# A change to a kernel

A Trainium2 kernel in Tile for eight cores. Each change is traced through the code before it is run; then its result is given, and at the end why.

## The inputs

From the reference program:

~~~python
kernel_name = 'mk_flamingo_gated_d1_seqx_r2_539c44'
~~~

The reference program's inputs, by name, type and shape, before any split over the cores:

~~~text
x: bfloat16 [16, 256, 2048]
ctx_4096: bfloat16 [16, 256, 2048]
g_xattn: bfloat16 [1]
g_ffn: bfloat16 [1]
L0_xattn_Wq: bfloat16 [256, 256]
L0_xattn_bq: bfloat16 [256]
L0_xattn_Wk: bfloat16 [256, 256]
L0_xattn_bk: bfloat16 [256]
L0_xattn_Wv: bfloat16 [256, 256]
L0_xattn_bv: bfloat16 [256]
L0_xattn_Wo: bfloat16 [256, 256]
L0_xattn_bo: bfloat16 [256]
L0_ffn_router_weight: bfloat16 [64, 2048]
L0_ffn_router_bias: bfloat16 [64]
L0_ffn_expert_bias: bfloat16 [64, 2048]
~~~

## The kernel

This version passes the check below.

~~~python
from concourse import mybir
import concourse.bass as bass
import concourse.tile as tile
from concourse.libnrt import logical_to_physical_core_id
from concourse.masks import make_identity
from concourse.replica_groups import CoreAddress, get_dma_mask_from_physical
BF = mybir.dt.bfloat16
F32 = mybir.dt.float32
ENG = mybir.EngineType
ALU = mybir.AluOpType
ACT = mybir.ActivationFunctionType
C, T, E, NB = 256, 2048, 64, 2
HD = 32
QW, KW = 49, 64
NW = 42
NP = NW // 2
GRP = ((0, 5), (5, 4), (9, 4), (13, 4), (17, 4))
PADK = QW * (NW - 1) + KW
PADQ = QW * NW
EPS = 1e-5
def input_shard_spec():
    b = (("core_a", "core_b", "hbm"), None, None)
    return {"x": b, "ctx_4096": b}
def route(arm):
    n4 = int(arm) // 128
    base = arm.logical - arm.logical % 8
    p0 = logical_to_physical_core_id(base, n4)
    t = CoreAddress.from_physical(p0)
    return t.pnc, t.rid, get_dma_mask_from_physical(int(arm) % 128, p0)
def kernel(tc, ins, outs):
    nc = tc.nc
    out = outs[0]
    x_d, c_d = ins["x"], ins["ctx_4096"]
    wd = {k: ins["L0_xattn_W" + k] for k in "qkvo"}
    bd = {k: ins["L0_xattn_b" + k] for k in "qkvo"}
    const = tc.alloc_tile_pool(name="const", bufs=1)
    work = tc.alloc_tile_pool(name="work", bufs=1)
    psum = tc.alloc_tile_pool(name="psum", bufs=1, space=bass.MemoryType.PSUM)
    def g_bank(shape, dt=F32):
        return psum.tile(shape, dt, name="g", bufs=2)
    land = [[const.tile([128, T], BF, name=f"land{s}_{r}")[:] if s >= 2 else nc.dram_tensor(f"land{s}_{r}", (128, T), BF, kind="Internal")[:, :]
             for r in range(1, 8)] for s in range(2 * NB)]
    ident = const.tile([128, 128], BF, name="ident")
    make_identity(nc, ident[:])
    xs, cs = [], []
    for b in range(NB):
        xs.append(const.tile([128, 2, T], BF, name=f"x{b}"))
        cs.append(const.tile([128, 2, PADK], BF, name=f"ctx{b}"))
    wraw = {}
    for k in "kvqo":
        wraw[k] = const.tile([128, 2, C], BF, name="wraw" + k)
        nc.scalar.dma_start(out=wraw[k][:], in_=wd[k][:, :].rearrange("(t p) c -> p t c", p=128))
    def load(dst, src, b, off):
        for h in range(2):
            nc.sync.dma_start(out=dst[b][:, h, off:off + T], in_=src[b, h * 128:(h + 1) * 128, :])
    load(cs, c_d, 0, 8)
    load(xs, x_d, 0, 0)
    rw = const.tile([E, T], BF, name="rw")
    nc.sync.dma_start(out=rw[:], in_=ins["L0_ffn_router_weight"][:, :])
    load(cs, c_d, 1, 8)
    load(xs, x_d, 1, 0)
    eb = const.tile([E + 1, T], BF, name="eb")
    nc.sync.dma_start(out=eb[0:E, :], in_=ins["L0_ffn_expert_bias"][:, :])
    brow = const.tile([8, 128], BF, name="brow")
    for i, k in enumerate("qkvo"):
        nc.gpsimd.dma_start(out=brow[2 * i:2 * i + 2, :], in_=bd[k][:].rearrange("(t p) -> t p", p=128))
    bvr = const.tile([1, C], BF, name="bvr")
    nc.gpsimd.dma_start(out=bvr[:], in_=bd["v"][:].unsqueeze(0))
    gg = const.tile([128, 2], BF, name="gg")
    nc.gpsimd.dma_start(out=gg[:, 0:1], in_=ins["g_xattn"][:].partition_broadcast(128))
    nc.gpsimd.dma_start(out=gg[:, 1:2], in_=ins["g_ffn"][:].partition_broadcast(128))
    rbb = const.tile([128, E], BF, name="rbb")
    nc.gpsimd.dma_start(out=rbb[:], in_=ins["L0_ffn_router_bias"][:].partition_broadcast(128))
    for ct in cs:
        nc.vector.memset(ct[:, :, 0:8], 0.0)
        nc.vector.memset(ct[:, :, 8 + T:PADK], 0.0)
    band = const.tile([128, QW], BF, name="band")
    nc.gpsimd.memset(band[:], 1.0)
    for g in range(2):
        sl = band[g * KW:(g + 1) * KW, :]
        nc.gpsimd.affine_select(out=sl, in_=sl, pattern=[[-1, QW]], base=0, channel_multiplier=1, compare_op=ALU.is_ge, fill=0.0)
        nc.gpsimd.affine_select(out=sl, in_=sl, pattern=[[1, QW]], base=15, channel_multiplier=-1, compare_op=ALU.is_ge, fill=0.0)
    ones = const.tile([128, HD], BF, name="ones")
    nc.vector.memset(ones[:], 1.0)
    onef = const.tile([128, 128], BF, name="onef")
    nc.vector.memset(onef[:], 1.0)
    mhalf = const.tile([128, 2], F32, name="mhalf")
    nc.vector.memset(mhalf[:], -0.5)
    padi = const.tile([1, 2, KW], BF, name="padi")
    nc.vector.memset(padi[:], 0.0)
    nc.vector.memset(padi[:, 0, 0:8], 1.0)
    nc.vector.memset(padi[:, 1, 8 + T - QW * (NW - 1):KW], 1.0)
    nc.vector.memset(eb[E:E + 1, :], 1.0)
    acc = const.tile([128, NB, len(GRP), 5], F32, name="acc")
    wT = {}
    def transpose_w(k):
        ps = g_bank([128, 2, C], BF)
        for ot in range(2):
            for ct in range(2):
                nc.tensor.transpose(ps[:, ct, ot * 128:(ot + 1) * 128], wraw[k][:, ot, ct * 128:(ct + 1) * 128], ident[:])
        return ps
    for k in "kvq":
        ps = transpose_w(k)
        wT[k] = const.tile([128, 2, C], BF, name="wT" + k)
        nc.vector.tensor_copy(wT[k][:], ps[:])
    ps = g_bank([128, 8], BF)
    nc.tensor.transpose(ps[:], brow[:], ident[0:8, 0:8])
    bcol = const.tile([128, 4, 2], BF, name="bcol")
    nc.vector.tensor_copy(bcol[:], ps[:].rearrange("p (k t) -> p k t", t=2))
    bias = const.tile([128, 4, 2], F32, name="bias")
    nc.vector.tensor_copy(bias[:], bcol[:])
    nbv = const.tile([1, C], BF, name="nbv")
    nc.vector.tensor_scalar(out=nbv[:], in0=bvr[:], scalar1=-1.0, scalar2=None, op0=ALU.mult)
    tg = const.tile([128, 2], F32, name="tg")
    nc.scalar.activation(tg[:], gg[:], ACT.Tanh)
    def late_consts():
        ps = transpose_w("o")
        wT["o"] = const.tile([128, 2, C], BF, name="wTo")
        nc.vector.tensor_scalar(out=wT["o"][:], in0=ps[:], scalar1=tg[:, 0:1], scalar2=None, op0=ALU.mult)
        ps = g_bank([128, 2])
        for ot in range(2):
            for ct in range(2):
                nc.tensor.matmul(ps[:, ot:ot + 1], lhsT=wT["o"][:, ct, ot * 128:(ot + 1) * 128], rhs=bcol[:, 2, ct:ct + 1], start=ct == 0, stop=ct == 1)
        bo2 = const.tile([128, 2], F32, name="bo2")
        nc.vector.scalar_tensor_tensor(out=bo2[:], in0=bias[:, 3, :], scalar=tg[:, 0:1], in1=ps[:], op0=ALU.mult, op1=ALU.add)
        wrT = const.tile([128, 16, E], BF, name="wrT")
        ps = g_bank([128, 16, E], BF)
        for j in range(16):
            nc.tensor.transpose(ps[:, j, :], rw[:, j * 128:(j + 1) * 128], ident[0:E, 0:E])
        nc.vector.tensor_copy(wrT[:], ps[:])
        sumw = const.tile([128, E], F32, name="sumw")
        ps = g_bank([128, E])
        for j in range(16):
            nc.tensor.matmul(ps[:], lhsT=onef[:], rhs=wrT[:, j, :], start=j == 0, stop=j == 15)
        nc.vector.tensor_copy(sumw[:], ps[:])
        return bo2, wrT, sumw
    def stats(src, ct, mv):
        st = work.tile([128, 4, 6], F32, name="st", bufs=2)
        for j in range(4):
            nc.vector.bn_stats(out=st[:, j, :], in_=src[:, ct, j * 512:(j + 1) * 512])
        nc.vector.bn_aggr(out=mv[:, ct, :], in_=st[:])
    def rstd_of(mv):
        r = work.tile([128, 2], F32, name="rstd", bufs=4)
        nc.vector.tensor_scalar(out=r[:], in0=mv[:, :, 1], scalar1=EPS, scalar2=None, op0=ALU.add)
        nc.gpsimd.tensor_tensor(out=r[:], in0=r[:], in1=mhalf[:], op=ALU.pow)
        return r
    def proj(b):
        ct_, x_ = cs[b], xs[b]
        kp = work.tile([128, 2, PADK], BF, name="kp", bufs=2)
        nc.gpsimd.memset(kp[:, :, 0:8], 0.0)
        nc.gpsimd.memset(kp[:, :, 8 + T:PADK], 0.0)
        for ot in range(2):
            for j in range(4):
                ps = g_bank([128, 512])
                for ct in range(2):
                    nc.tensor.matmul(ps[:], lhsT=wT["k"][:, ct, ot * 128:(ot + 1) * 128], rhs=ct_[:, ct, 8 + j * 512:8 + (j + 1) * 512], start=ct == 0, stop=ct == 1)
                nc.scalar.activation(kp[:, ot, 8 + j * 512:8 + (j + 1) * 512], ps[:], ACT.Identity, bias=bias[:, 1, ot:ot + 1])
        mv = work.tile([128, 2, 2], F32, name="mv1", bufs=2)
        for ct in range(2):
            stats(x_, ct, mv)
        r = rstd_of(mv)
        wqs = work.tile([128, 2, C], BF, name="wqs", bufs=2)
        mhl = work.tile([128, 2, 2], BF, name="mhl", bufs=2)
        for ct in range(2):
            nc.vector.tensor_scalar(out=wqs[:, ct, :], in0=wT["q"][:, ct, :], scalar1=r[:, ct:ct + 1], scalar2=None, op0=ALU.mult)
        nc.vector.tensor_copy(mhl[:, :, 0], mv[:, :, 0])
        nc.vector.tensor_tensor(out=mhl[:, :, 1], in0=mv[:, :, 0], in1=mhl[:, :, 0], op=ALU.subtract)
        ps = g_bank([128, 2, 2])
        for ot in range(2):
            for ct in range(2):
                nc.tensor.matmul(ps[:, ot, :], lhsT=wqs[:, ct, ot * 128:(ot + 1) * 128], rhs=mhl[:, ct, :], start=ct == 0, stop=ct == 1)
        qb = work.tile([128, 2], F32, name="qb", bufs=2)
        nc.vector.tensor_tensor(out=qb[:], in0=bias[:, 0, :], in1=ps[:, :, 0], op=ALU.subtract)
        nc.vector.tensor_tensor(out=qb[:], in0=qb[:], in1=ps[:, :, 1], op=ALU.subtract)
        vp = work.tile([128, NP, C], BF, name="vp", bufs=2)
        for i0 in range(0, NP, 2):
            n = min(2, NP - i0)
            ps = g_bank([128, 2, C])
            for i in range(n):
                p = i0 + i
                pad = {0: 0, NP - 1: 1}.get(p)
                for ct in range(2):
                    for g in range(2):
                        t0 = (2 * p + g) * QW
                        nc.tensor.matmul(ps[g * KW:(g + 1) * KW, i, :], lhsT=ct_[:, ct, t0:t0 + KW], rhs=wT["v"][:, ct, :], start=ct == 0, stop=ct == 1 and (pad is None or pad != g),
                                         tile_position=(0, g * KW))
                if pad is not None:
                    nc.tensor.matmul(ps[pad * KW:(pad + 1) * KW, i, :], lhsT=padi[:, pad, :], rhs=nbv[:], start=False, stop=True, tile_position=(0, pad * KW))
            nc.scalar.copy(vp[:, i0:i0 + n, :], ps[:, 0:n, :])
        qp = work.tile([128, 2, PADQ], BF, name="qp", bufs=2)
        nc.gpsimd.memset(qp[:, :, T:PADQ], 0.0)
        for ot in range(2):
            for j in range(4):
                ps = g_bank([128, 512])
                for ct in range(2):
                    nc.tensor.matmul(ps[:], lhsT=wqs[:, ct, ot * 128:(ot + 1) * 128], rhs=x_[:, ct, j * 512:(j + 1) * 512], start=ct == 0, stop=ct == 1)
                nc.vector.tensor_scalar(out=qp[:, ot, j * 512:(j + 1) * 512], in0=ps[:], scalar1=qb[:, ot:ot + 1], scalar2=None, op0=ALU.add)
        return kp, vp, qp
    def attn(b, kp, vp, qp):
        for k, (p0, n_) in enumerate(GRP):
            n = n_ * QW
            P = []
            for r in range(4):
                s = psum.tile([128, 512], F32, name="s", bufs=2)
                for hh in range(2):
                    for i in range(n_):
                        for g in range(2):
                            w = 2 * (p0 + i) + g
                            nc.tensor.matmul(s[g * KW:(g + 1) * KW, hh * n + i * QW:hh * n + (i + 1) * QW], lhsT=kp[r * HD:(r + 1) * HD, hh, w * QW:w * QW + KW],
                                             rhs=qp[r * HD:(r + 1) * HD, hh, w * QW:(w + 1) * QW], start=True, stop=True, tile_position=(r * HD, g * KW))
                p = work.tile([128, 2 * n], BF, name="p", bufs=8)
                nc.scalar.activation(p[:], s[:, 0:2 * n], ACT.Exp, scale=HD ** -0.5, accum_out=acc[:, b, k, r:r + 1])
                pv = p[:].rearrange("p (w q) -> p w q", q=QW)
                nc.gpsimd.tensor_tensor(out=pv, in0=pv, in1=band[:].unsqueeze(1).to_broadcast([128, 2 * n_, QW]), op=ALU.mult)
                P.append(p)
            d = psum.tile([128, 2, 512], F32, name="o", bufs=2)
            for r in range(4):
                for g in range(2):
                    nc.tensor.matmul(d[r * HD:(r + 1) * HD, g, 0:2 * n], lhsT=ones[g * KW:(g + 1) * KW, :], rhs=P[r][g * KW:(g + 1) * KW, :],
                                     start=True, stop=True, tile_position=(g * KW, r * HD))
            rec = work.tile([128, 2, 2 * n], F32, name="rec", bufs=2)
            nc.scalar.activation(rec[:], d[:, :, 0:2 * n], ACT.Ln)
            nc.scalar.activation(rec[:], rec[:], ACT.Exp, scale=-1.0, accum_out=acc[:, b, k, 4:5])
            o = psum.tile([128, 2, 512], F32, name="o", bufs=2)
            for i in range(n_):
                for hh in range(2):
                    for r in range(4):
                        h = 4 * hh + r
                        for g in range(2):
                            nc.tensor.matmul(o[r * HD:(r + 1) * HD, g, hh * n + i * QW:hh * n + (i + 1) * QW], lhsT=vp[g * KW:(g + 1) * KW, p0 + i, h * HD:(h + 1) * HD],
                                             rhs=P[r][g * KW:(g + 1) * KW, hh * n + i * QW:hh * n + (i + 1) * QW], start=True, stop=True, tile_position=(g * KW, r * HD))
            for g in range(2):
                dst = qp[:, :, 2 * p0 * QW:2 * (p0 + n_) * QW].rearrange("p h (i g q) -> p h g i q", g=2, q=QW)[:, :, g]
                nc.vector.tensor_tensor(out=dst, in0=o[:, g, 0:2 * n].rearrange("p (h i q) -> p h i q", h=2, q=QW),
                                        in1=rec[:, g, :].rearrange("p (h i q) -> p h i q", h=2, q=QW), op=ALU.mult)
        return qp
    def ffn(b, ao, bo2, wrT, sumw):
        x_ = xs[b]
        mv = work.tile([128, 2, 2], F32, name="mv2", bufs=2)
        x2T = work.tile([128, 16, C], BF, name="x2T")
        for j in range(4):
            for ot in range(2):
                ps = g_bank([128, 512])
                for ct in range(2):
                    nc.tensor.matmul(ps[:], lhsT=wT["o"][:, ct, ot * 128:(ot + 1) * 128], rhs=ao[:, ct, j * 512:(j + 1) * 512], start=ct == 0, stop=False)
                nc.tensor.matmul(ps[:], lhsT=ident[:], rhs=x_[:, ot, j * 512:(j + 1) * 512], start=False, stop=True)
                nc.scalar.activation(x_[:, ot, j * 512:(j + 1) * 512], ps[:], ACT.Identity, bias=bo2[:, ot:ot + 1])
            ps = g_bank([128, 4, C], BF)
            for i in range(4):
                for ot in range(2):
                    nc.tensor.transpose(ps[:, i, ot * 128:(ot + 1) * 128], x_[:, ot, (4 * j + i) * 128:(4 * j + i + 1) * 128], ident[:])
            nc.vector.tensor_copy(x2T[:, 4 * j:4 * j + 4, :], ps[:])
        for ot in range(2):
            stats(x_, ot, mv)
        r = rstd_of(mv)
        nm = work.tile([128, 2], F32, name="nm", bufs=2)
        nc.vector.tensor_scalar(out=nm[:], in0=mv[:, :, 0], scalar1=-1.0, scalar2=None, op0=ALU.mult)
        for ot in range(2):
            ps = g_bank([128, E])
            for j in range(16):
                nc.tensor.matmul(ps[:], lhsT=x2T[:, j, ot * 128:(ot + 1) * 128], rhs=wrT[:, j, :], start=j == 0, stop=j == 15)
            l = work.tile([128, E], F32, name="l", bufs=2)
            nc.vector.scalar_tensor_tensor(out=l[:], in0=sumw[:], scalar=nm[:, ot:ot + 1], in1=ps[:], op0=ALU.mult, op1=ALU.add)
            nc.vector.scalar_tensor_tensor(out=l[:], in0=l[:], scalar=r[:, ot:ot + 1], in1=rbb[:], op0=ALU.mult, op1=ALU.add)
            m8 = work.tile([128, 8], F32, name="m8", bufs=2)
            nc.vector.max(m8[:], l[:])
            nmx = work.tile([128, 1], F32, name="nmx", bufs=2)
            nc.vector.tensor_scalar(out=nmx[:], in0=m8[:, 0:1], scalar1=-1.0, scalar2=None, op0=ALU.mult)
            e = work.tile([128, E], F32, name="e", bufs=2)
            se = work.tile([128, 1], F32, name="se", bufs=2)
            nc.scalar.activation(e[:], l[:], ACT.Exp, bias=nmx[:], accum_out=se[:])
            lr = work.tile([128, E], F32, name="lr", bufs=2)
            nc.vector.match_replace(out=lr[:], in_to_replace=m8[:], in_values=l[:], imm_value=-3e38)
            sw = work.tile([128, 1], F32, name="sw", bufs=2)
            nc.vector.scalar_tensor_tensor(out=e[:], in0=lr[:], scalar=-2e38, in1=e[:], op0=ALU.is_le, op1=ALU.mult, accum_out=sw[:])
            cc_ = work.tile([128, 4], F32, name="cc_", bufs=2)
            nc.vector.reciprocal(cc_[:, 0:1], se[:])
            nc.vector.tensor_tensor(out=cc_[:, 0:1], in0=cc_[:, 0:1], in1=tg[:, 1:2], op=ALU.mult)
            wdn = work.tile([128, E + 1], BF, name="wdn", bufs=2)
            nc.vector.tensor_scalar(out=wdn[:, 0:E], in0=e[:], scalar1=cc_[:, 0:1], scalar2=None, op0=ALU.mult)
            nc.vector.tensor_scalar(out=cc_[:, 1:2], in0=sw[:], scalar1=cc_[:, 0:1], scalar2=r[:, ot:ot + 1], op0=ALU.mult, op1=ALU.mult)
            nc.vector.tensor_scalar(out=cc_[:, 2:3], in0=cc_[:, 1:2], scalar1=1.0, scalar2=None, op0=ALU.add)
            nc.vector.tensor_tensor(out=wdn[:, E:E + 1], in0=cc_[:, 1:2], in1=nm[:, ot:ot + 1], op=ALU.mult)
            ps = g_bank([E + 1, 128], BF)
            nc.tensor.transpose(ps[:], wdn[:], ident[:])
            wdT = work.tile([E + 1, 128], BF, name="wdT", bufs=2)
            nc.vector.tensor_copy(wdT[:], ps[:])
            for j in range(4):
                ps = g_bank([128, 512])
                nc.tensor.matmul(ps[:], lhsT=wdT[:], rhs=eb[:, j * 512:(j + 1) * 512], start=True, stop=True)
                sl = x_[:, ot, j * 512:(j + 1) * 512]
                nc.vector.scalar_tensor_tensor(out=sl, in0=sl, scalar=cc_[:, 2:3], in1=ps[:], op0=ALU.mult, op1=ALU.add)
    with tc.collective(replica_groups=[list(range(8))], shared_outs=[l for ls in land for l in ls], sems=2 * NB * 7) as cc:
        nxt = proj(0)
        bo2, wrT, sumw = late_consts()
        for b in range(NB):
            ao = attn(b, *nxt)
            if b + 1 < NB:
                nxt = proj(b + 1)
            ffn(b, ao, bo2, wrT, sumw)
            for h in range(2):
                s = 2 * b + h
                for arm in tc.SwitchCoreId([ENG.Pool, ENG.SP], n=256):
                    rank = arm.logical % 8
                    if rank == 0:
                        if s == 0:
                            cc.wait_entry_barrier(synchronizes=[])
                        nc.sync.dma_start(out=out[b, h * 128:(h + 1) * 128, :], in_=xs[b][:, h, :])
                        for r in range(1, 8):
                            cc.wait_inc(cc.sems[s * 7 + r - 1], 16 if r < 4 else 8, acquire=[land[s][r - 1]])
                            nc.sync.dma_start(out=out[2 * r + b, h * 128:(h + 1) * 128, :], in_=land[s][r - 1])
                    else:
                        pid, rid, mask = route(arm)
                        cc.remote_dma(land[s][rank - 1], xs[b][:, h, :], remote_sem=cc.sems[s * 7 + rank - 1], pid=pid, routing_id=rid, dma_engine_mask=mask)
    psum.release()
    work.release()
    const.release()
~~~

## The check

Each version is built for the chip and then run in the instruction-level simulator with its race detector on. The run must end, and the outputs must be finite and agree with the reference within bounds. A version can fail by a data race, a semaphore race, a deadlock, NaN or inf, wrong values, a read of memory that it has not written, or a refusal by the build. The simulator fills memory that was never written with NaN and refuses most reads of bytes that still belong to an earlier tile. Tile gives a tile its slot at its first write; tiles of one tag take their slots in the order in which the code first writes them, while other ready work may be reordered; a deadlock over slots is found when the kernel is built.

## Change 1, to the kernel above

~~~diff
--- before.py
+++ after.py
@@ -18,6 +18,7 @@
 PADK = QW * (NW - 1) + KW
 PADQ = QW * NW
 EPS = 1e-5
+DOWN = 2.0 ** -27
 def input_shard_spec():
     b = (("core_a", "core_b", "hbm"), None, None)
     return {"x": b, "ctx_4096": b}
@@ -49,20 +50,31 @@
     wraw = {}
     for k in "kvqo":
         wraw[k] = const.tile([128, 2, C], BF, name="wraw" + k)
-        nc.scalar.dma_start(out=wraw[k][:], in_=wd[k][:, :].rearrange("(t p) c -> p t c", p=128))
-    def load(dst, src, b, off):
-        for h in range(2):
-            nc.sync.dma_start(out=dst[b][:, h, off:off + T], in_=src[b, h * 128:(h + 1) * 128, :])
-    load(cs, c_d, 0, 8)
-    load(xs, x_d, 0, 0)
+    def load_w(eng, k):
+        eng.dma_start(out=wraw[k][:], in_=wd[k][:, :].rearrange("(t p) c -> p t c", p=128))
+    def load(dst, src, b, off, h):
+        nc.sync.dma_start(out=dst[b][:, h, off:off + T], in_=src[b, h * 128:(h + 1) * 128, :])
+    warm = const.tile([1, 1], F32, name="warm")
+    nc.vector.memset(warm[:], 0.0)
+    load_w(nc.scalar, "k")
+    load(cs, c_d, 0, 8, 0)
+    load(cs, c_d, 0, 8, 1)
+    load_w(nc.scalar, "v")
+    nc.scalar.activation(warm[:], warm[:], ACT.Exp)
+    load(xs, x_d, 0, 0, 0)
+    load_w(nc.sync, "q")
+    load(xs, x_d, 0, 0, 1)
     rw = const.tile([E, T], BF, name="rw")
+    eb = const.tile([E + 1, T], BF, name="eb")
+    for h in range(2):
+        load(cs, c_d, 1, 8, h)
+    load_w(nc.sync, "o")
     nc.sync.dma_start(out=rw[:], in_=ins["L0_ffn_router_weight"][:, :])
-    load(cs, c_d, 1, 8)
-    load(xs, x_d, 1, 0)
-    eb = const.tile([E + 1, T], BF, name="eb")
+    for h in range(2):
+        load(xs, x_d, 1, 0, h)
     nc.sync.dma_start(out=eb[0:E, :], in_=ins["L0_ffn_expert_bias"][:, :])
     brow = const.tile([8, 128], BF, name="brow")
-    for i, k in enumerate("qkvo"):
+    for i, k in ((1, "k"), (2, "v"), (0, "q"), (3, "o")):
         nc.gpsimd.dma_start(out=brow[2 * i:2 * i + 2, :], in_=bd[k][:].rearrange("(t p) -> t p", p=128))
     bvr = const.tile([1, C], BF, name="bvr")
     nc.gpsimd.dma_start(out=bvr[:], in_=bd["v"][:].unsqueeze(0))
@@ -80,8 +92,15 @@
         sl = band[g * KW:(g + 1) * KW, :]
         nc.gpsimd.affine_select(out=sl, in_=sl, pattern=[[-1, QW]], base=0, channel_multiplier=1, compare_op=ALU.is_ge, fill=0.0)
         nc.gpsimd.affine_select(out=sl, in_=sl, pattern=[[1, QW]], base=15, channel_multiplier=-1, compare_op=ALU.is_ge, fill=0.0)
-    ones = const.tile([128, HD], BF, name="ones")
-    nc.vector.memset(ones[:], 1.0)
+    sel = const.tile([128, 11, 32], BF, name="sel")
+    nc.vector.memset(sel[:], 0.0)
+    nc.vector.memset(sel[:].rearrange("p a b -> p (a b)")[:, 0:320:33], DOWN)
+    nc.vector.memset(sel[:, 10, 0:1], DOWN)
+    nc.vector.memset(sel[:, 10, 10:32], DOWN)
+    nc.vector.memset(sel[:, 0, 8:32], DOWN)
+    rsel = const.tile([128, 10, 4, 32], BF, name="rsel")
+    nc.gpsimd.memset(rsel[:], 0.0)
+    nc.gpsimd.affine_select(out=rsel[:], in_=rsel[:], pattern=[[-1, 10], [-32, 4], [0, 32]], base=0, channel_multiplier=1, compare_op=ALU.not_equal, fill=1.0)
     onef = const.tile([128, 128], BF, name="onef")
     nc.vector.memset(onef[:], 1.0)
     mhalf = const.tile([128, 2], F32, name="mhalf")
@@ -90,8 +109,6 @@
     nc.vector.memset(padi[:], 0.0)
     nc.vector.memset(padi[:, 0, 0:8], 1.0)
     nc.vector.memset(padi[:, 1, 8 + T - QW * (NW - 1):KW], 1.0)
-    nc.vector.memset(eb[E:E + 1, :], 1.0)
-    acc = const.tile([128, NB, len(GRP), 5], F32, name="acc")
     wT = {}
     def transpose_w(k):
         ps = g_bank([128, 2, C], BF)
@@ -102,7 +119,7 @@
     for k in "kvq":
         ps = transpose_w(k)
         wT[k] = const.tile([128, 2, C], BF, name="wT" + k)
-        nc.vector.tensor_copy(wT[k][:], ps[:])
+        nc.scalar.copy(wT[k][:], ps[:])
     ps = g_bank([128, 8], BF)
     nc.tensor.transpose(ps[:], brow[:], ident[0:8, 0:8])
     bcol = const.tile([128, 4, 2], BF, name="bcol")
@@ -113,16 +130,20 @@
     nc.vector.tensor_scalar(out=nbv[:], in0=bvr[:], scalar1=-1.0, scalar2=None, op0=ALU.mult)
     tg = const.tile([128, 2], F32, name="tg")
     nc.scalar.activation(tg[:], gg[:], ACT.Tanh)
+    tgd = const.tile([128, 1], F32, name="tgd")
+    nc.vector.tensor_scalar(out=tgd[:], in0=tg[:, 0:1], scalar1=DOWN, scalar2=None, op0=ALU.mult)
     def late_consts():
+        nc.vector.memset(eb[E:E + 1, :], 1.0)
         ps = transpose_w("o")
         wT["o"] = const.tile([128, 2, C], BF, name="wTo")
-        nc.vector.tensor_scalar(out=wT["o"][:], in0=ps[:], scalar1=tg[:, 0:1], scalar2=None, op0=ALU.mult)
+        nc.vector.tensor_scalar(out=wT["o"][:], in0=ps[:], scalar1=tgd[:], scalar2=None, op0=ALU.mult)
         ps = g_bank([128, 2])
         for ot in range(2):
             for ct in range(2):
                 nc.tensor.matmul(ps[:, ot:ot + 1], lhsT=wT["o"][:, ct, ot * 128:(ot + 1) * 128], rhs=bcol[:, 2, ct:ct + 1], start=ct == 0, stop=ct == 1)
         bo2 = const.tile([128, 2], F32, name="bo2")
-        nc.vector.scalar_tensor_tensor(out=bo2[:], in0=bias[:, 3, :], scalar=tg[:, 0:1], in1=ps[:], op0=ALU.mult, op1=ALU.add)
+        nc.vector.tensor_scalar(out=bo2[:], in0=ps[:], scalar1=1.0 / DOWN, scalar2=None, op0=ALU.mult)
+        nc.vector.scalar_tensor_tensor(out=bo2[:], in0=bias[:, 3, :], scalar=tg[:, 0:1], in1=bo2[:], op0=ALU.mult, op1=ALU.add)
         wrT = const.tile([128, 16, E], BF, name="wrT")
         ps = g_bank([128, 16, E], BF)
         for j in range(16):
@@ -209,18 +230,18 @@
                             nc.tensor.matmul(s[g * KW:(g + 1) * KW, hh * n + i * QW:hh * n + (i + 1) * QW], lhsT=kp[r * HD:(r + 1) * HD, hh, w * QW:w * QW + KW],
                                              rhs=qp[r * HD:(r + 1) * HD, hh, w * QW:(w + 1) * QW], start=True, stop=True, tile_position=(r * HD, g * KW))
                 p = work.tile([128, 2 * n], BF, name="p", bufs=8)
-                nc.scalar.activation(p[:], s[:, 0:2 * n], ACT.Exp, scale=HD ** -0.5, accum_out=acc[:, b, k, r:r + 1])
+                nc.scalar.activation(p[:], s[:, 0:2 * n], ACT.Exp, scale=HD ** -0.5)
                 pv = p[:].rearrange("p (w q) -> p w q", q=QW)
                 nc.gpsimd.tensor_tensor(out=pv, in0=pv, in1=band[:].unsqueeze(1).to_broadcast([128, 2 * n_, QW]), op=ALU.mult)
                 P.append(p)
             d = psum.tile([128, 2, 512], F32, name="o", bufs=2)
-            for r in range(4):
-                for g in range(2):
-                    nc.tensor.matmul(d[r * HD:(r + 1) * HD, g, 0:2 * n], lhsT=ones[g * KW:(g + 1) * KW, :], rhs=P[r][g * KW:(g + 1) * KW, :],
-                                     start=True, stop=True, tile_position=(g * KW, r * HD))
-            rec = work.tile([128, 2, 2 * n], F32, name="rec", bufs=2)
-            nc.scalar.activation(rec[:], d[:, :, 0:2 * n], ACT.Ln)
-            nc.scalar.activation(rec[:], rec[:], ACT.Exp, scale=-1.0, accum_out=acc[:, b, k, 4:5])
+            for m in range(2 * n_):
+                for r in range(4):
+                    for g in range(2):
+                        nc.tensor.matmul(d[r * HD:(r + 1) * HD, g, 0:QW], lhsT=sel[g * KW:(g + 1) * KW, 10 if m == 0 and n_ == 5 else m, :],
+                                         rhs=P[r][g * KW:(g + 1) * KW, m * QW:(m + 1) * QW], start=m == 0, stop=m == 2 * n_ - 1, tile_position=(g * KW, r * HD))
+            rec = work.tile([128, 2, QW], BF, name="rec", bufs=2)
+            nc.vector.reciprocal(rec[:], d[:, :, 0:QW])
             o = psum.tile([128, 2, 512], F32, name="o", bufs=2)
             for i in range(n_):
                 for hh in range(2):
@@ -229,10 +250,15 @@
                         for g in range(2):
                             nc.tensor.matmul(o[r * HD:(r + 1) * HD, g, hh * n + i * QW:hh * n + (i + 1) * QW], lhsT=vp[g * KW:(g + 1) * KW, p0 + i, h * HD:(h + 1) * HD],
                                              rhs=P[r][g * KW:(g + 1) * KW, hh * n + i * QW:hh * n + (i + 1) * QW], start=True, stop=True, tile_position=(g * KW, r * HD))
+            t0, t1 = 2 * p0 * QW, 2 * (p0 + n_) * QW
             for g in range(2):
-                dst = qp[:, :, 2 * p0 * QW:2 * (p0 + n_) * QW].rearrange("p h (i g q) -> p h g i q", g=2, q=QW)[:, :, g]
-                nc.vector.tensor_tensor(out=dst, in0=o[:, g, 0:2 * n].rearrange("p (h i q) -> p h i q", h=2, q=QW),
-                                        in1=rec[:, g, :].rearrange("p (h i q) -> p h i q", h=2, q=QW), op=ALU.mult)
+                dst = qp[:, :, t0:t1].rearrange("p h (i g q) -> p h g i q", g=2, q=QW)[:, :, g]
+                nc.scalar.copy(dst, o[:, g, 0:2 * n].rearrange("p (h i q) -> p h i q", h=2, q=QW))
+            rp = psum.tile([128, 2, 512], F32, name="o", bufs=2)
+            for m in range(2 * n_):
+                hh, i = divmod(m, n_)
+                nc.tensor.matmul(rp[:, hh, i * 2 * QW:(i + 1) * 2 * QW], lhsT=rsel[:, m].rearrange("p r c -> p (r c)"), rhs=rec[:].rearrange("p g q -> p (g q)"), start=True, stop=True)
+            nc.vector.tensor_tensor(out=qp[:, :, t0:t1], in0=qp[:, :, t0:t1], in1=rp[:, :, 0:2 * n], op=ALU.mult)
         return qp
     def ffn(b, ao, bo2, wrT, sumw):
         x_ = xs[b]
~~~

### Trace

1. Hunks in the diff's order.
- `DOWN = 2.0 ** -27` is a new constant.
- Loads: `load_w` puts "k" and "v" on the Scalar queue and "q" and "o" on the Sync queue. `load` takes `h`. A new `warm` tile [1,1] appears, and the `brow` loop is reordered.
- `ones` becomes `sel` [128,11,32] and `rsel` [128,10,4,32].
- The memset of `eb[E:E+1]` moves into `late_consts`, and `acc` is removed.
- The `wT` copies for "kvq" go to the scalar engine.
- `tgd` is added, `wT["o"]` is scaled by it, and `bo2` takes two instructions.
- `attn`: Exp loses `accum_out`, `d` shrinks to 49 columns with an accumulation over `m`, `rec` becomes bf16 [128,2,49], `o` is copied raw into `qp`, and a third "o"-tagged tile `rp` multiplies `qp`.

2. Loads. Does each raw weight and input half still arrive?
- `load_w` is called for k, v, q, o, each into its own `wraw` tile.
- `load` is called for cs0 h=0,1, xs0 h=0,1, and cs1 and xs1 in loops. That makes all eight halves.
- `rw` and `eb[0:E]` are still loaded.
- Every destination is a `const` tile of its own name, so reordering the queue reuses no slot.
- `warm` is memset before the in-place Exp and nothing reads it later.

3. Does `brow` keep its rows? The pairs (1,k), (2,v), (0,q), (3,o) write rows 2:4, 4:6, 0:2 and 6:8. After the transpose, `bcol` index 0 is q, 1 is k, 2 is v and 3 is o. The readers are `bias[:, 1]` for k, `bias[:, 0]` for q, `bcol[:, 2]` for v and `bias[:, 3]` for o, so they agree.

4. Who writes row 64 of `eb` before its read? `late_consts()` runs ahead of the batch loop. The reader `rhs=eb[:, j * 512:(j + 1) * 512]` is in `ffn`, traced later. The DMA covers partitions 0..63 and the memset covers partition 64, so the two writes are disjoint. Both precede the read in trace order.

5. `sel` by hand. Flattened, 0:320:33 gives 0, 33, 66, ..., 297, which is (a,b)=(0,0),(1,1),...,(9,9).
- Slice 10 gets column 0 and columns 10..31.
- Slice 0 additionally gets columns 8..31.
- For n_=5, m=0 uses slice 10 and m=1..9 use their diagonals. Rows 0..9 hold the ten sums and rows 10..31 repeat sum 0.
- For n_=4, m=0 uses slice 0, so rows 0 and 8..31 are filled, and m=1..7 fill rows 1..7.
- No row of any quadrant stays zero. This matters because `reciprocal` of zero gives inf, and inf times a zero of `rsel` gives NaN.

6. Does the accumulation in `d` clear another group's bits? The output is `d[r * HD:(r + 1) * HD, g, 0:QW]`, with 2 KiB per g, so g selects the bank and r the quadrant. `start=m == 0` occurs once per (r,g). The Trainium skill (PSUM page) gives the zero region as one bank times the written quadrants, so the eight groups are independent although interleaved. Row tile g*64 always writes bank g, so two different row tiles never share a bank.

7. Do the `P` columns agree? `P` was filled at hh*n+i*49 with n=n_*49. The new read is m*49. With m=hh*n_+i this is the same column. For n_=5, m=7 (hh=1, i=2) both give 343. The last is m=9: 441..489 of 490.

8. `rsel`. The select value is k − m − 32r. `not_equal` keeps the zero and fills 1.0 where k=32r+m. Partition k=32r+m of `rec` holds head r+4hh, window pair i. Output partition 32r+c therefore receives exactly that row for every c. The lhsT is [128,128], the rhs is [128,98] bf16, and both lie in SBUF.

9. Placement in `rp`. m goes to bank hh, columns i*98..i*98+97, inner order g then q. The `qp` column is t0+(2i+g)*49+q, and `rp[:, :, 0:2 * n]` uses the same order. The largest column is 489, inside 512. Could repeated `start=True` in one bank lose data? The skill's PSUM page says it clears bits and not data. The columns are disjoint and nothing accumulates there, so the earlier columns stay. For the last group, t1=2*21*49=2058=PADQ, which is in bounds.

10. "o" slots: two, each of two banks, with 2 "s" and 2 "g" banks beside them, 8 in total. In group 0, `d` takes slot A, `o` takes B, and `rp` needs A. `d` is released after the reciprocal, which `rp`'s operand `rec` requires anyway. Group 1's `d` needs B, released after the two scalar copies. Its `o` needs A, released after the vector multiply, and its `rp` needs B again, after its own reciprocal. The copies wait only for `o`'s matmuls, and the multiply waits only for the copies and `rp`. No release waits on a later tile, so no cycle appears.

11. Hazards on `qp`. The score matmuls of this group read its columns before the copies overwrite them. That dependency lies on the tile and runs through `P` as well. The next group reads other columns. The multiply reads `qp` in place over an identical pattern, with one SBUF and one PSUM input. The skill's limit of one PSUM tensor for VectorE holds. The `nc.scalar.copy` operands are partition plus (h,i,q) on both sides, reading PSUM fp32 and writing SBUF bf16.

12. Scale. `rec`=2^27/sum, so `qp` ends as attention times 2^27. `wT["o"]` is tanh(g)*W*2^-27, a power-of-two shift that stays normal in bf16. `bo2` becomes ps*2^27 + bias*tg, with ps=W'·bv carrying 2^-27. The sum equals the earlier expression. `tgd` is a float32 [128,1] scalar written before `late_consts`. The residual term passes through `ident` unscaled and lands in the same accumulation as the rescaled product, so units match.

13. Is the precision enough? `rec`, the raw `o` and the product are each rounded to bf16, at most about 0.2–0.4 % each. Before, only the product was rounded. The term is then gated by tanh(g) and added to a bf16 residual. The exponent range is wide: exp values are unshifted, but only extreme logits would overflow, and the earlier code used the same exps. For padded queries `qp` is zero, exp is 1, and the banded sum is nonzero.

14. Would the build object to `reciprocal` writing bf16? It is elementwise, not an accumulation, and its destination is SBUF. The Trainium skill does not state a restriction here. The `affine_select` on `rsel` has three free dimensions and runs on GpSimd in SBUF. The `wT` copies on the scalar engine read a bf16 PSUM tile, which is legal for reads.

15. Space. `rec` shrinks by about 7.4 KB over its two buffers. `sel` plus `rsel` add about 3.3 KB, and `ones` and `acc` are gone. The total falls. No reader of `ones` or `acc` remains in the printed code.

16. Weighing. No certain fault emerges. The riskiest new access is the `rsel` matmul over all 128 rows of `rec`, where one zero row of `d` would give NaN. It is closed by `nc.vector.memset(sel[:, 10, 10:32], DOWN)` and `nc.vector.memset(sel[:, 0, 8:32], DOWN)`. What doubt remains lies in bf16 tolerance and in the builder's view of the bf16 reciprocal. The forecast is a pass.

Verdict before the run: it passes the check (chance of passing: 87 in 100).

### Result

The version was refused by the build.

~~~text
ValueError: Not accumulating in float32! This might be a precision bug. Fix or silence `with nc.allow_low_precision(reason=...):`
~~~

## Trying a fix

The message names neither a line nor a tile. Its complaint, a result not kept in float32, fits the one new kind of access: `nc.vector.reciprocal(rec[:], d[:, :, 0:QW])`, whose output `rec` the change makes `BF`. Step 14 weighed this instruction and wrongly let it through as elementwise. The other printed call, `nc.vector.reciprocal(cc_[:, 0:1], se[:])`, writes an `F32` tile, and bf16 outputs of `tensor_copy`, `tensor_scalar` and `nc.scalar.copy` stood in the passing kernel. No other new line accumulates outside an `F32` PSUM tile. A repair can give the reciprocal a float32 destination and still hand the `rp` matmul a bf16 `rhs` beside the bf16 `rsel`. A float32 tile followed by a plain cast supplies both, and leaves `rsel` and its matmul unchanged.

~~~diff
--- before.py
+++ after.py
@@ -241,6 +241,8 @@
                         nc.tensor.matmul(d[r * HD:(r + 1) * HD, g, 0:QW], lhsT=sel[g * KW:(g + 1) * KW, 10 if m == 0 and n_ == 5 else m, :],
                                          rhs=P[r][g * KW:(g + 1) * KW, m * QW:(m + 1) * QW], start=m == 0, stop=m == 2 * n_ - 1, tile_position=(g * KW, r * HD))
+            recf = work.tile([128, 2, QW], F32, name="recf", bufs=2)
+            nc.vector.reciprocal(recf[:], d[:, :, 0:QW])
             rec = work.tile([128, 2, QW], BF, name="rec", bufs=2)
-            nc.vector.reciprocal(rec[:], d[:, :, 0:QW])
+            nc.vector.tensor_copy(rec[:], recf[:])
             o = psum.tile([128, 2, 512], F32, name="o", bufs=2)
             for i in range(n_):
~~~

The reciprocal now writes float32, and the rounding to bf16 is a separate copy of a form that the kernel already used. `recf` costs 2 × 98 × 4 = 784 bytes per partition over two buffers, far less than the old `rec` freed. `d` is still released after the reciprocal, so the order over the "o" slots holds. What remains is the bf16 rounding of `rec` and of the raw `o`, and any refusal that the first message hid; both look unlikely. Chance of passing: 86 in 100.

The patched version passed the check.

The pass confirms that the float32 destination removes the build's refusal and that no second fault was hidden; the patched version was not run on a chip. The patch cures the fault for the check: the reciprocal's result is kept in float32 and rounded in a separate copy. It gives up one vector copy for each group and 784 bytes per partition. The printed code shows no other place to mend.

## Why change 1 failed

The rule that decides is the builder's: `nc.vector.reciprocal` wants a float32 output unless low precision is allowed explicitly. It comes from the message together with the run, not from the arithmetic, since a reciprocal sums nothing. Before the change `rec` was an F32 tile filled by two scalar activations, `Ln` and then `Exp` with `scale=-1.0`, so no vector reciprocal in `attn` met this guard.

On a chip. The build refuses this version, so no program exists and nothing reaches a chip.

The trace in hindsight. Step 14 went wrong. It asked exactly the right question, "Would the build object to `reciprocal` writing bf16?", then closed it with "It is elementwise, not an accumulation". That assumed that the builder's guard follows the mathematics of the operation, and it took the lack of a known rule as permission.

The check counts a refusal by the build as a failure, but it does not name the builder's rule on low precision. The printed code showed a contrast: the untouched reciprocal in `ffn` writes `cc_`, an F32 tile, whereas the new one writes a `BF` tile. That contrast does not prove the rule, but it marks the call as unproven; the rule itself has to be known from the builder. Step 16 kept "the builder's view of the bf16 reciprocal" as a doubt, yet ranked the `rsel` matmul as the riskiest access.

The worry over bf16 tolerance in steps 13 and 16 did not come true: the patched version still rounds `rec` to bf16 before the matmul and agrees with the reference within the bounds. The recounted numbers stand: 7,448 bytes saved on `rec`, 3,264 added by `sel` and `rsel`, column 343 for m=7, and 2058 for the last `t1`.

To carry over. When a change gives `nc.vector.reciprocal` a bf16 output, expect the builder to refuse it outside `nc.allow_low_precision(reason=...)`, although a reciprocal accumulates nothing; a float32 output followed by a cast passes.
